# A change to a kernel

A Trainium2 kernel in raw Bass for eight cores. Each change is traced through the code before it is run; then its result is given, and at the end why.

## The inputs

The reference program's inputs, by name, type and shape, before any split over the cores:

~~~text
dense_ctx: float32 [1024, 16]
ids: int32 [1024, 39]
tbl_0: float32 [1000, 32]
tbl_1: float32 [1250, 32]
tbl_2: float32 [1000, 32]
tbl_3: float32 [1250, 32]
tbl_4: float32 [1000, 32]
tbl_5: float32 [1250, 32]
tbl_6: float32 [12500, 32]
tbl_7: float32 [1000, 32]
tbl_8: float32 [12500, 32]
tbl_9: float32 [12500, 32]
tbl_10: float32 [12500, 32]
tbl_11: float32 [125000, 32]
tbl_12: float32 [1250, 32]
tbl_13: float32 [1000, 32]
tbl_14: float32 [12500, 32]
tbl_15: float32 [125000, 32]
tbl_16: float32 [1250, 32]
tbl_17: float32 [1250, 32]
tbl_18: float32 [125000, 32]
tbl_19: float32 [12500, 32]
tbl_20: float32 [125000, 32]
tbl_21: float32 [125000, 32]
tbl_22: float32 [12500, 32]
tbl_23: float32 [12500, 32]
tbl_24: float32 [1250, 32]
tbl_25: float32 [1000, 32]
tbl_26: float32 [125000, 32]
tbl_27: float32 [12500, 32]
tbl_28: float32 [12500, 32]
tbl_29: float32 [12500, 32]
tbl_30: float32 [1000, 32]
tbl_31: float32 [1250, 32]
tbl_32: float32 [1000, 32]
tbl_33: float32 [1000, 32]
tbl_34: float32 [12500, 32]
tbl_35: float32 [1250, 32]
tbl_36: float32 [12500, 32]
tbl_37: float32 [1250, 32]
tbl_38: float32 [12500, 32]
W_top1: float32 [208, 512]
b_top1: float32 [512]
W_top2: float32 [512, 256]
b_top2: float32 [256]
W_top3: float32 [256, 1]
L0_rec_W1: float32 [1521, 128]
L0_rec_W2: float32 [2496, 128]
~~~

## The kernel

This version passes the check below.

~~~python
from contextlib import ExitStack
import numpy as np
import concourse.bass as bass
from concourse import mybir
from concourse.alu_op_type import AluOpType as ALU
F32 = mybir.dt.float32
BF16 = mybir.dt.bfloat16
U16 = mybir.dt.uint16
ACT = mybir.ActivationFunctionType
CORES = 8
B_ALL, F, D = 1024, 39, 32
B = B_ALL // CORES
K1, K2 = 128, 128
H = K1 // 2
DENSE = 16
TOP1, TOP2 = 512, 256
P = 128
Q = P // D
R = 4
BLOCK = Q * R
NBLK = B // BLOCK
NB = R * P
A = P // BLOCK
GATHERS = -(-F // A)
FPAD = GATHERS * A
PARTS = 3
PF = PARTS * FPAD
GROUPS = 3
GF = GROUPS * F
SHIFTS = [4, 3]
RIGHTS = len(SHIFTS)
LEFTS = max(SHIFTS)
CHUNKS = sum(SHIFTS)
PLANES = LEFTS + RIGHTS + 2
HALF = NB // 2
QF = Q * F
GRAM = H + F
DIAGS = 3
RUNS = 2
RRUN = R // RUNS
I2 = -(-F // 2)
KEPT_STEPS = I2
SIDE = RRUN * Q
M1, M2 = TOP1 // P, TOP2 // P
ONE = 0x3F80
ZERO_STEPS = KEPT_STEPS // GATHERS
AHEAD = 1
PIECES = [(0, GATHERS - 1), (GATHERS - 1, GATHERS)]
LAST = NBLK - 1
SPARE = FPAD - 1
MOVED = F - (GATHERS - 1) * A
assert MOVED == NBLK - 1 and SPARE == F
def partners(s):
    return sum(s < n for n in SHIFTS)
def chunk(s, p):
    return (2 * p + s) if s < 2 else (5, 6)[p] if s == 2 else 4
STEPS = [((0, 1), 0), ((0, 1), 1), ((3, 2), 0), ((2,), 1)]
LEFT_BANK = {0: 2, 1: 3, 3: 0, 2: 1}
def pair_fields(p, s):
    g, i = np.divmod(np.arange(GF), F)
    return (i + s) % F, (i + CHUNKS * g + sum(SHIFTS[:p + 1]) - 1) % F
def kept_places():
    return [(H * (i % 2), i // 2, i) for i in range(F)]
def one_hot():
    out = np.zeros((P, PLANES, P), np.uint16)
    arrays = [(np.arange(P) + s) % F for s in range(LEFTS)] + [pair_fields(p, 0)[1] for p in range(RIGHTS)]
    for n, field in enumerate(arrays):
        for part in range(PARTS):
            out[part * FPAD + field, n, np.arange(len(field))] = ONE
    out[np.arange(P), LEFTS + RIGHTS, np.arange(P)] = ONE
    out[np.arange(P), LEFTS + RIGHTS + 1, 2 * (np.arange(P) // D) + 1] = ONE
    return out
def dlrm_tower(nc, ids, table, one_hot_bits, identity, w1_pairs, w1_mirrored, w1_kept, w1_kept_mirrored,
               w2, w_top1, b_top1, w_top2, b_top2, w_top3, dense_t, out):
    with ExitStack() as ctx:
        def sb(name, shape, dt=F32):
            return ctx.enter_context(nc.sbuf_tensor(name, shape, dt))
        def pb(name, shape):
            return ctx.enter_context(nc.psum_tensor(name, shape, F32))
        def sem(name):
            return ctx.enter_context(nc.semaphore(name))
        ids_raw = sb("ids_raw", [P, NBLK + 1, GATHERS], mybir.dt.int32)
        idx = sb("idx", [P, NBLK, GATHERS], mybir.dt.int32)
        rows = sb("rows", [P, NBLK, GATHERS, D])
        xh = sb("xh", [P, NBLK, R, H + PF])
        xt = sb("xt", [PF, 2, NB], BF16)
        right = sb("right", [P, RIGHTS, NB])
        prod = sb("prod", [GF, 2, CHUNKS, NB])
        h1t = sb("h1t", [P, 2, HALF])
        xdiag = sb("xdiag", [P, DIAGS, R, Q, F])
        gh = sb("gh", [P, I2, NBLK, RUNS, SIDE])
        gx = sb("gx", [P, KEPT_STEPS, NBLK, RUNS, SIDE])
        bits = sb("bits", [P, PLANES, P], U16)
        ident = sb("ident", [P, P])
        w1s = sb("w1s", [GF, CHUNKS, H])
        w2s = sb("w2s", [P, I2, K2])
        w1k = sb("w1k", [P, KEPT_STEPS, K1 - H])
        w1k_a = sb("w1k_a", [P, KEPT_STEPS, K1 - H])
        w1k_b = sb("w1k_b", [P, KEPT_STEPS, K1 - H])
        wt1a = sb("wt1a", [K2, TOP1])
        wt1b = sb("wt1b", [H + DENSE, TOP1])
        wt2 = sb("wt2", [P, M1, TOP2])
        wt3 = sb("wt3", [P, M2])
        bt1 = sb("bt1", [P, M1])
        bt2 = sb("bt2", [P, M2])
        z2 = sb("z2", [K2, B])
        z1 = sb("z1", [H + DENSE, B])
        t1 = sb("t1", [P, M1, B])
        t2 = sb("t2", [P, M2, B])
        y = sb("y", [1, B])
        w1a = sb("w1a", [GF, CHUNKS, H])
        w1b = sb("w1b", [GF, CHUNKS, H])
        ps_pairs = pb("ps_pairs", [P, LEFTS, NB])
        ps_turn = pb("ps_turn", [P, NB])
        ps_tail = pb("ps_tail", [P, 1 + RUNS, NB])
        ps_xt = ps_turn[:].bitcast(BF16)[0:PF, 0:NB]
        high = xh[:].bitcast(BF16)[:, :, :, 2 * H + 1::2]
        picks = bits[:].bitcast(BF16)
        ident_b = picks[:, LEFTS + RIGHTS, :]
        own = bits[:, LEFTS + RIGHTS + 1, 0:2 * Q].bitcast(F32)
        NBANKS = LEFTS
        def main_of(n):
            return ps_tail[:, RUNS * (n % 2)]
        def gram_of(n):
            return ps_tail[:, n % 2:n % 2 + RUNS, 0:RRUN * QF].rearrange("j b (e i) -> j i b e", e=SIDE)
        ids_in = sem("ids_in")
        bits_in = sem("bits_in")
        w1_in = sem("w1_in")
        ident_in = sem("ident_in")
        weights_in = sem("weights_in")
        idx_ready = sem("idx_ready")
        idx_moved = sem("idx_moved")
        spare_zeroed = sem("spare_zeroed")
        gathered = [[sem(f"gathered{n}_{piece}") for piece in range(len(PIECES))] for n in range(NBLK)]
        out_done = sem("out_done")
        w1_added = sem("w1_added")
        w1_ready = sem("w1_ready")
        gx_zeroed = sem("gx_zeroed")
        w1k_ready = sem("w1k_ready")
        x_turned = sem("x_turned")
        rest_ready = sem("rest_ready")
        parts_ready = sem("parts_ready")
        xt_in_psum = sem("xt_in_psum")
        xt_ready = sem("xt_ready")
        diag_ready = sem("diag_ready")
        right_in_psum = sem("right_in_psum")
        right_ready = sem("right_ready")
        left_in_psum = sem("left_in_psum")
        prod_ready = sem("prod_ready")
        prod_used = sem("prod_used")
        h1t_ready = sem("h1t_ready")
        h1_turned = sem("h1_turned")
        h1_ready = sem("h1_ready")
        gram_full = sem("gram_full")
        gh_ready = sem("gh_ready")
        gx_ready = sem("gx_ready")
        bank_full = sem("bank_full")
        bank_read = sem("bank_read")
        block = ctx.enter_context(nc.Block())
        order = ([("sum2",), ("kept",)] + [("top1", m) for m in range(M1)] + [("top2", m) for m in range(M2)]
                 + [("top3", 0)])
        use = {what: n for n, what in enumerate(order)}
        bank = {what: ps_pairs[:, n % NBANKS] for what, n in use.items()}
        bank["kept",] = main_of(NBLK)
        fifth = [slice(n * I2 // 5, (n + 1) * I2 // 5) for n in range(5)]
        weights = ([(w1k_a[:, 0:10], w1_kept[:, 0:10]), (w1k_b[:, 0:10], w1_kept_mirrored[:, 0:10]),
                    (w1k_a[:, 10:], w1_kept[:, 10:]), (w1k_b[:, 10:], w1_kept_mirrored[:, 10:])]
                   + [(w2s[:, at], w2[:, at]) for at in fifth]
                   + [(wt1b[0:H], w_top1[0:H]), (wt1b[H:], w_top1[H + K2:]), (z1[H:], dense_t), (bt1[:], b_top1),
                      (bt2[:], b_top2), (wt3[:], w_top3), (wt1a[:], w_top1[H:H + K2]), (wt2[:, 0:2], w_top2[:, 0:2]),
                      (wt2[:, 2:], w_top2[:, 2:])])
        W_ALL = 16 * len(weights)
        FIRST, PER_BLOCK = 3, 2
        @block.sync
        def _(sp):
            sp.dma_start(ids_raw[:], ids).then_inc(ids_in, 16)
            sp.dma_start(bits[:], one_hot_bits).then_inc(bits_in, 16)
            sp.wait_ge(idx_ready, 1)
            for k in range(MOVED):
                sp.dma_start(idx[A - 1::A, k, GATHERS - 1:], idx[k::A, LAST, GATHERS - 1:]).then_inc(idx_moved, 16)
            sp.dma_start(w1a[:], w1_pairs).then_inc(w1_in, 16)
            sp.dma_start(w1b[:], w1_mirrored).then_inc(w1_in, 16)
            sp.dma_start(ident[:], identity).then_inc(ident_in, 16)
            sp.wait_ge(x_turned, len(PIECES))
            for dst, src in weights[:FIRST]:
                sp.dma_start(dst, src).then_inc(weights_in, 16)
            for n in range(NBLK):
                sp.wait_ge(right_ready, RIGHTS * n + 1)
                for dst, src in weights[FIRST + PER_BLOCK * n:FIRST + PER_BLOCK * (n + 1)]:
                    sp.dma_start(dst, src).then_inc(weights_in, 16)
        @block.gpsimd
        def _(pool):
            def gather(n, g):
                piece = next(k for k, (first, end) in enumerate(PIECES) if first <= g < end)
                nc.gpsimd.indirect_dma_start(
                    rows[:, n, g, :], None, table,
                    bass.IndirectOffsetOnAxis(ap=idx[:, n, g:g + 1], axis=0)).then_inc(gathered[n][piece], 16)
            def make_diag(n, q):
                if q == 0:
                    if n == 0:
                        pool.wait_ge(bits_in, 16)
                    if n >= DIAGS:
                        pool.wait_ge(gram_full, n - DIAGS + 1)
                    pool.wait_ge(x_turned, len(PIECES) * (n + 1))
                nc.gpsimd.tensor_scalar(xdiag[:, n % DIAGS, :, q, :], xh[:, n, :, H:GRAM], own[:, q:q + 1], None,
                                        op0=ALU.mult).then_inc(diag_ready, 1)
            def zero_gx(k):
                nc.gpsimd.memset(gx[:, k * ZERO_STEPS:(k + 1) * ZERO_STEPS], 0.0).then_inc(gx_zeroed, 1)
            pool.wait_ge(idx_ready, 1)
            for n in range(NBLK):
                for g in range(GATHERS - 1 if n == LAST else GATHERS):
                    if n == 1:
                        zero_gx(g)
                    if n == 0 and g == GATHERS - 1:
                        nc.gpsimd.memset(xh[:, LAST, :, H + SPARE:H + FPAD], 0.0).then_inc(spare_zeroed, 1)
                        pool.wait_ge(idx_moved, 16 * MOVED)
                    gather(n, g)
                if n >= AHEAD:
                    for q in range(Q):
                        make_diag(n - AHEAD, q)
            for n in range(NBLK - AHEAD, NBLK):
                for q in range(Q):
                    make_diag(n, q)
        @block.vector
        def _(dve):
            dve.wait_ge(ids_in, 16)
            nc.vector.tensor_tensor(idx[:], ids_raw[:, 0:NBLK], ids_raw[:, NBLK:].broadcast_to([P, NBLK, GATHERS]),
                                    ALU.add).then_inc(idx_ready, 1)
            dve.wait_ge(w1_in, 32)
            nc.vector.tensor_tensor(w1s[:], w1a[:], w1b[:], ALU.add).then_inc(w1_added, 1)
            dve.wait_ge(w1_added, 1)
            same = chunk(SHIFTS[0] - 1, 0)
            nc.vector.tensor_copy(w1s[0:F, same, :], w1a[0:F, same, :]).then_inc(w1_ready, 1)
            def x_part(n, part, piece):
                first, end = PIECES[piece]
                return slice(H + part * FPAD + first * A, H + part * FPAD + end * A)
            def high_half(n, part, piece):
                at = x_part(n, part, piece)
                return high[:, n, :, at.start - H:at.stop - H]
            def turn(n, piece):
                first, end = PIECES[piece]
                dve.wait_ge(gathered[n][piece], 16 * (end - first))
                nc.vector.transpose(xh[:, n, :, x_part(n, 0, piece)].rearrange("p r (g a) -> p g r a", a=A),
                                    rows[:, n, first:end].rearrange("p g (r a) -> p g r a", a=A)).then_inc(x_turned, 1)
            def split_once(n, piece, turned):
                dve.wait_ge(x_turned, turned)
                nc.vector.tensor_tensor(xh[:, n, :, x_part(n, 1, piece)], xh[:, n, :, x_part(n, 0, piece)],
                                        high_half(n, 0, piece), ALU.subtract).then_inc(rest_ready, 1)
            def split_twice(n, piece, turned):
                dve.wait_ge(rest_ready, turned)
                nc.vector.tensor_tensor(xh[:, n, :, x_part(n, 2, piece)], xh[:, n, :, x_part(n, 1, piece)],
                                        high_half(n, 1, piece), ALU.subtract).then_inc(parts_ready, 1)
            def bring(n):
                if n < LAST:
                    for piece in range(len(PIECES)):
                        turn(n, piece)
                        split_once(n, piece, len(PIECES) * n + piece + 1)
                        split_twice(n, piece, len(PIECES) * n + piece + 1)
                else:
                    turn(n, 0)
                    split_once(n, 0, len(PIECES) * (n + 1))
                    split_twice(n, 0, len(PIECES) * (n + 1))
            def bring_moved():
                dve.wait_ge(spare_zeroed, 1)
                dve.wait_ge(x_turned, len(PIECES) * LAST)
                nc.vector.tensor_copy(xh[:, LAST, :, H + F - MOVED:H + F],
                                      xh[:, 0:MOVED, :, H + SPARE].rearrange("p n r -> p r n")).then_inc(x_turned, 1)
                split_once(LAST, 1, len(PIECES) * LAST + 1)
                split_twice(LAST, 1, len(PIECES) * LAST + 1)
            def products(n, step):
                lefts, p = STEPS[step]
                if step < 2:
                    dve.wait_ge(right_ready, RIGHTS * n + step + 1)
                if step % 2 == 0:
                    dve.wait_ge(left_in_psum, LEFTS * n + 2 * (step // 2 + 1))
                if n >= 2:
                    dve.wait_ge(prod_used, len(STEPS) * (n - 2) + step + 1)
                first, count = chunk(lefts[0], p), len(lefts)
                bank0 = LEFT_BANK[lefts[0]]
                nc.vector.tensor_tensor(prod[:, n % 2, first:first + count, :], ps_pairs[0:GF, bank0:bank0 + count, :],
                                        right[0:GF, p].unsqueeze(1).broadcast_to([GF, count, NB]),
                                        ALU.mult).then_inc(prod_ready, 1)
            bring(0)
            for n in range(NBLK):
                for step in range(len(STEPS) - 1):
                    products(n, step)
                if n + 1 < NBLK:
                    bring(n + 1)
                products(n, len(STEPS) - 1)
                if n == LAST - 2:
                    bring_moved()
            dve.wait_ge(weights_in, W_ALL)
            nc.vector.tensor_tensor(w1k[:], w1k_a[:], w1k_b[:], ALU.add).then_inc(w1k_ready, 1)
            dve.wait_ge(gram_full, NBLK)
            dve.wait_ge(gh_ready, NBLK)
            for odd in range(2):
                steps = len(range(odd, F, 2))
                last = nc.vector.tensor_copy(gx[odd * H:odd * H + F, 0:steps, NBLK - 1],
                                             gram_of(NBLK - 1)[H:GRAM, odd::2])
            last.then_inc(gx_ready, 1)
        @block.scalar
        def _(act):
            def move_xt(n):
                act.wait_ge(xt_in_psum, n + 1)
                if n >= 2:
                    act.wait_ge(left_in_psum, LEFTS * (n - 1))
                nc.scalar.copy(xt[:, n % 2], ps_xt).then_inc(xt_ready, 1)
            def move_right(n, p):
                act.wait_ge(right_in_psum, RIGHTS * n + p + 1)
                nc.scalar.copy(right[0:GF, p], ps_pairs[0:GF, p]).then_inc(right_ready, 1)
            def move_h1t(n):
                act.wait_ge(prod_used, len(STEPS) * (n + 1))
                if n >= 2:
                    act.wait_ge(h1_turned, n - 1)
                nc.scalar.copy(h1t[:, n % 2, :], main_of(n)[:, 0:HALF]).then_inc(h1t_ready, 1)
            def move_h1(n):
                act.wait_ge(h1_turned, n + 1)
                dst = xh[:, n, :, 0:H].rearrange("p (b r) k -> p r b k", b=2)
                nc.scalar.copy(dst, main_of(n)[:, HALF:NB].rearrange("p (r b k) -> p r b k", r=R // 2, b=2))\
                  .then_inc(h1_ready, 1)
            def move_gh(n):
                act.wait_ge(gram_full, n + 1)
                for odd in range(2):
                    steps = len(range(odd, F, 2))
                    last = nc.scalar.copy(gh[odd * H:(odd + 1) * H, 0:steps, n], gram_of(n)[0:H, odd::2])
                last.then_inc(gh_ready, 1)
            def move_gx(n):
                if n == 0:
                    act.wait_ge(gx_zeroed, GATHERS)
                act.wait_ge(gram_full, n + 1)
                for odd in range(2):
                    steps = len(range(odd, F, 2))
                    last = nc.scalar.copy(gx[odd * H:odd * H + F, 0:steps, n], gram_of(n)[H:GRAM, odd::2])
                last.then_inc(gx_ready, 1)
            for n in range(NBLK + 1):
                if n < NBLK:
                    move_xt(n)
                if n >= 1:
                    move_h1t(n - 1)
                if n < NBLK:
                    move_right(n, 0)
                    move_right(n, 1)
                if n >= 1:
                    move_h1(n - 1)
                    move_gh(n - 1)
                if 1 <= n < NBLK:
                    move_gx(n - 1)
            def in_order(dst):
                return dst.rearrange("k (n q r) -> k n r q", q=Q, r=R)
            def as_summed(src):
                return src.rearrange("k (n r q) -> k n r q", q=Q, r=R)
            act.wait_ge(bank_full, use["sum2",] + 1)
            nc.scalar.copy(in_order(z2[:]), as_summed(bank["sum2",][:, 0:B])).then_inc(bank_read, 1)
            act.wait_ge(bank_full, use["kept",] + 1)
            for half in range(2):
                last = nc.scalar.copy(in_order(z1[0:K1 - H, half * B // 2:(half + 1) * B // 2]),
                                      as_summed(bank["kept",][half * H:(half + 1) * H, 0:B // 2]))
            last.then_inc(bank_read, 1)
            act.wait_ge(weights_in, W_ALL)
            for stage, count, dst, bias in (("top1", M1, t1, bt1), ("top2", M2, t2, bt2)):
                for m in range(count):
                    act.wait_ge(bank_full, use[stage, m] + 1)
                    nc.scalar.activation(dst[:, m, :], bank[stage, m][:, 0:B], ACT.Relu,
                                         bias=bias[:, m:m + 1]).then_inc(bank_read, 1)
            last = use["top3", 0]
            act.wait_ge(bank_full, last + 1)
            nc.scalar.copy(y[:], bank["top3", 0][0:1, 0:B]).then_inc(bank_read, 1)
            act.wait_ge(bank_read, last + 1)
            act.dma_start(out.rearrange("b o -> o b"), y[:]).then_inc(out_done, 16)
            act.wait_ge(out_done, 16)
        @block.tensor
        def _(pe):
            def turn_x(n):
                pe.wait_ge(parts_ready, len(PIECES) * (n + 1))
                if n >= 1:
                    pe.wait_ge(xt_ready, n)
                for r in range(R):
                    last = nc.tensor.transpose(ps_xt[:, r * P:(r + 1) * P], high[:, n, r], ident_b)
                last.then_inc(xt_in_psum, 1)
            def spread_right(n, p):
                if n >= 1:
                    pe.wait_ge(prod_ready, len(STEPS) * (n - 1) + 3 + p)
                nc.tensor.matmul(ps_pairs[:, p, :], picks[0:PF, LEFTS + p, :], xt[:, n % 2, :], start=True, stop=True)\
                  .then_inc(right_in_psum, 1)
            def spread_left(n, s):
                if s < 2:
                    if n >= 1:
                        pe.wait_ge(prod_ready, len(STEPS) * (n - 1) + 2)
                else:
                    pe.wait_ge(right_ready, RIGHTS * n + LEFT_BANK[s] + 1)
                nc.tensor.matmul(ps_pairs[:, LEFT_BANK[s], :], picks[0:PF, s, :], xt[:, n % 2, :], start=True, stop=True)\
                  .then_inc(left_in_psum, 1)
            def spread(n):
                pe.wait_ge(xt_ready, n + 1)
                spread_right(n, 0)
                spread_left(n, 0)
                spread_left(n, 1)
                spread_right(n, 1)
            def contract(n, s):
                if n == 0 and s == 0:
                    pe.wait_ge(w1_ready, 1)
                if n >= 2 and s == 0:
                    pe.wait_ge(gh_ready, n - 1)
                    pe.wait_ge(gx_ready, n - 1)
                pe.wait_ge(prod_ready, len(STEPS) * n + s + 1)
                for c in sorted(chunk(t, STEPS[s][1]) for t in STEPS[s][0]):
                    for half in range(2):
                        last = nc.tensor.matmul(main_of(n)[half * H:(half + 1) * H, 0:HALF], w1s[:, c, :],
                                                prod[:, n % 2, c, half * HALF:(half + 1) * HALF],
                                                start=(c == 0), stop=(c == CHUNKS - 1))
                last.then_inc(prod_used, 1)
            def turn_h1(n):
                if n == 0:
                    pe.wait_ge(ident_in, 16)
                pe.wait_ge(h1t_ready, n + 1)
                for r in range(R // 2):
                    at = slice(r * P, (r + 1) * P)
                    last = nc.tensor.transpose(main_of(n)[:, HALF:NB][:, at], h1t[:, n % 2, at], ident[:])
                last.then_inc(h1_turned, 1)
            def grams(n):
                pe.wait_ge(h1_ready, n + 1)
                pe.wait_ge(diag_ready, Q * (n + 1))
                if n >= 1:
                    pe.wait_ge(gh_ready, n)
                    pe.wait_ge(gx_ready, n)
                for k in range(RUNS):
                    for i in range(RRUN):
                        r = k * RRUN + i
                        last = nc.tensor.matmul(ps_tail[0:GRAM, n % 2 + k, i * QF:(i + 1) * QF], xh[:, n, r, 0:GRAM],
                                                xdiag[:, n % DIAGS, r].rearrange("p q i -> p (q i)"),
                                                start=True, stop=True)
                last.then_inc(gram_full, 1)
            def sum2():
                pe.wait_ge(weights_in, W_ALL)
                pe.wait_ge(gh_ready, NBLK)
                for n in range(I2):
                    of = slice(0, P if 2 * n + 1 < F else H)
                    last = nc.tensor.matmul(bank["sum2",][:, 0:B], w2s[of, n, :],
                                            gh[of, n].rearrange("k j b e -> k (j b e)"),
                                            start=(n == 0), stop=(n == I2 - 1))
                last.then_inc(bank_full, 1)
            def kept():
                pe.wait_ge(w1k_ready, 1)
                pe.wait_ge(gx_ready, NBLK)
                for n in range(KEPT_STEPS):
                    of = slice(0, F if n == KEPT_STEPS - 1 else H + F)
                    for half in range(2):
                        last = nc.tensor.matmul(bank["kept",][half * H:(half + 1) * H, 0:B // 2], w1k[of, n, :],
                                                gx[of, n, half * NBLK // 2:(half + 1) * NBLK // 2]
                                                .rearrange("k j b e -> k (j b e)"),
                                                start=(n == 0), stop=(n == KEPT_STEPS - 1))
                last.then_inc(bank_full, 1)
            def top(stage, outputs, operands):
                for k, (x, weight, made_by) in enumerate(operands):
                    pe.wait_ge(bank_read, use[made_by] + 1)
                    for m in outputs:
                        c = use[stage, m]
                        if k == 0 and c - NBANKS >= 0:
                            pe.wait_ge(bank_read, c - NBANKS + 1)
                        w = weight(m)
                        last = nc.tensor.matmul(bank[stage, m][0:w.shape[-1], 0:B], w, x[:],
                                                start=(k == 0), stop=(k == len(operands) - 1))
                        if k == len(operands) - 1:
                            last.then_inc(bank_full, 1)
            pe.wait_ge(bits_in, 16)
            for n in range(NBLK + 1):
                if n < NBLK:
                    turn_x(n)
                if n >= 1:
                    contract(n - 1, len(STEPS) - 1)
                if n < NBLK:
                    spread(n)
                if n >= 1:
                    turn_h1(n - 1)
                if n < NBLK:
                    spread_left(n, 3)
                    spread_left(n, 2)
                if n >= 1:
                    grams(n - 1)
                if n < NBLK:
                    for step in range(len(STEPS) - 1):
                        contract(n, step)
            sum2()
            kept()
            top("top1", range(M1), [(z2, lambda m: wt1a[:, m * P:(m + 1) * P], ("sum2",)),
                                    (z1, lambda m: wt1b[:, m * P:(m + 1) * P], ("kept",))])
            top("top2", range(M2), [(t1[:, k], lambda m, k=k: wt2[:, k, m * P:(m + 1) * P], ("top1", k))
                                    for k in range(M1)])
            top("top3", range(1), [(t2[:, k], lambda m, k=k: wt3[:, k:k + 1], ("top2", k)) for k in range(M2)])
def kernel(**inputs):
    from concourse import bacc
    from concourse.bass_utils import run_bass_kernel_spmd
    nc = bacc.Bacc("TRN2", target_bir_lowering=False, num_devices=1)
    per_core = [{} for _ in range(CORES)]
    def give(name, a, split=False):
        whole = None if split else np.ascontiguousarray(a)
        for core, arrays in enumerate(per_core):
            arrays[name] = np.ascontiguousarray(a[core]) if split else whole
        a = per_core[0][name]
        return nc.dram_tensor(name, a.shape, mybir.dt.from_np(a.dtype), kind="ExternalInput").ap()
    tables = [np.asarray(inputs[f"tbl_{f}"]) for f in range(F)]
    fields = np.minimum(np.arange(FPAD), F - 1)
    ids = np.asarray(inputs["ids"])[:, fields].reshape(CORES, NBLK, Q, R, GATHERS, A)
    ids = ids.transpose(0, 2, 3, 5, 1, 4).reshape(CORES, P, NBLK, GATHERS)
    start = np.concatenate([[0], np.cumsum([len(t) for t in tables])]).astype(np.int32)[fields]
    start = np.tile(start.reshape(GATHERS, A).T, (BLOCK, 1))
    ids = np.concatenate([ids, np.broadcast_to(start[None, :, None], (CORES, P, 1, GATHERS))], axis=2)
    w1 = np.asarray(inputs["L0_rec_W1"]).reshape(F, F, K1)
    forward = np.zeros((GF, CHUNKS, H), w1.dtype)
    mirrored = np.zeros((GF, CHUNKS, H), w1.dtype)
    for p in range(RIGHTS):
        for s in range(SHIFTS[p]):
            i, j = pair_fields(p, s)
            forward[:, chunk(s, p)], mirrored[:, chunk(s, p)] = w1[i, j, 0:H], w1[j, i, 0:H]
    forward[(GROUPS - 1) * F:, chunk(0, RIGHTS - 1)] = 0
    mirrored[(GROUPS - 1) * F:, chunk(0, RIGHTS - 1)] = 0
    w2 = np.asarray(inputs["L0_rec_W2"]).reshape(F, H, K2)
    w2_rows = np.zeros((P, I2, K2), w2.dtype)
    for odd in range(2):
        steps = len(range(odd, F, 2))
        w2_rows[odd * H:(odd + 1) * H, :steps] = w2[odd::2].transpose(1, 0, 2)
    kept = np.zeros((2, P, KEPT_STEPS, K1 - H), w1.dtype)
    for at, n, i in kept_places():
        kept[0, at:at + i + 1, n] = w1[i, :i + 1, H:]
        kept[1, at:at + i, n] = w1[:i, i, H:]
    out = nc.dram_tensor("out", (B, 1), F32, kind="ExternalOutput").ap()
    dlrm_tower(
        nc, give("ids", ids, split=True), give("table", np.concatenate(tables)),
        give("one_hot", one_hot()), give("identity", np.eye(P, dtype=np.float32)),
        give("w1_pairs", forward), give("w1_mirrored", mirrored),
        give("w1_kept", kept[0]), give("w1_kept_mirrored", kept[1]), give("w2", w2_rows),
        give("w_top1", np.asarray(inputs["W_top1"])),
        give("b_top1", np.asarray(inputs["b_top1"]).reshape(M1, P).T),
        give("w_top2", np.asarray(inputs["W_top2"]).reshape(M1, P, TOP2).transpose(1, 0, 2)),
        give("b_top2", np.asarray(inputs["b_top2"]).reshape(M2, P).T),
        give("w_top3", np.asarray(inputs["W_top3"]).reshape(M2, P).T),
        give("dense_t", np.asarray(inputs["dense_ctx"]).reshape(CORES, B, DENSE).transpose(0, 2, 1), split=True), out)
    results = run_bass_kernel_spmd(nc, per_core, core_ids=list(range(CORES))).results
    return np.concatenate([results[core]["out"] for core in range(CORES)], axis=0)
~~~

## The check

Each version is built for the chip and then run in the instruction-level simulator with its race detector on. The run must end, and the outputs must be finite and agree with the reference within bounds. A version can fail by a data race, a semaphore race, a deadlock, NaN or inf, wrong values, a read of memory that it has not written, or a refusal by the build. The simulator fills memory that was never written with NaN and refuses most reads of bytes that still belong to an earlier tile.

## Change 1, to the kernel above

~~~diff
--- before.py
+++ after.py
@@ -47,6 +47,7 @@
 AHEAD = 1
 PIECES = [(0, GATHERS - 1), (GATHERS - 1, GATHERS)]
 LAST = NBLK - 1
+WEIGHTS_ADDED = 3
 SPARE = FPAD - 1
 MOVED = F - (GATHERS - 1) * A
 assert MOVED == NBLK - 1 and SPARE == F
@@ -136,7 +137,10 @@
         w1_added = sem("w1_added")
         w1_ready = sem("w1_ready")
         gx_zeroed = sem("gx_zeroed")
+        w1k_in = sem("w1k_in")
         w1k_ready = sem("w1k_ready")
+        late_gh_ready = sem("late_gh_ready")
+        late_gx_ready = sem("late_gx_ready")
         x_turned = sem("x_turned")
         rest_ready = sem("rest_ready")
         parts_ready = sem("parts_ready")
@@ -169,8 +173,9 @@
                    + [(wt1b[0:H], w_top1[0:H]), (wt1b[H:], w_top1[H + K2:]), (z1[H:], dense_t), (bt1[:], b_top1),
                       (bt2[:], b_top2), (wt3[:], w_top3), (wt1a[:], w_top1[H:H + K2]), (wt2[:, 0:2], w_top2[:, 0:2]),
                       (wt2[:, 2:], w_top2[:, 2:])])
-        W_ALL = 16 * len(weights)
-        FIRST, PER_BLOCK = 3, 2
+        KEPT_LOADS = 4
+        W_ALL = 16 * (len(weights) - KEPT_LOADS)
+        FIRST, PER_BLOCK = 4, 2
         @block.sync
         def _(sp):
             sp.dma_start(ids_raw[:], ids).then_inc(ids_in, 16)
@@ -182,8 +187,8 @@
             sp.dma_start(w1b[:], w1_mirrored).then_inc(w1_in, 16)
             sp.dma_start(ident[:], identity).then_inc(ident_in, 16)
             sp.wait_ge(x_turned, len(PIECES))
-            for dst, src in weights[:FIRST]:
-                sp.dma_start(dst, src).then_inc(weights_in, 16)
+            for dst, src in weights[:KEPT_LOADS]:
+                sp.dma_start(dst, src).then_inc(w1k_in, 16)
             for n in range(NBLK):
                 sp.wait_ge(right_ready, RIGHTS * n + 1)
                 for dst, src in weights[FIRST + PER_BLOCK * n:FIRST + PER_BLOCK * (n + 1)]:
@@ -289,15 +294,18 @@
                 products(n, len(STEPS) - 1)
                 if n == LAST - 2:
                     bring_moved()
-            dve.wait_ge(weights_in, W_ALL)
-            nc.vector.tensor_tensor(w1k[:], w1k_a[:], w1k_b[:], ALU.add).then_inc(w1k_ready, 1)
-            dve.wait_ge(gram_full, NBLK)
-            dve.wait_ge(gh_ready, NBLK)
+                if n == WEIGHTS_ADDED:
+                    dve.wait_ge(w1k_in, 16 * KEPT_LOADS)
+                    nc.vector.tensor_tensor(w1k[:], w1k_a[:], w1k_b[:], ALU.add).then_inc(w1k_ready, 1)
+            dve.wait_ge(gram_full, LAST + RUNS)
             for odd in range(2):
                 steps = len(range(odd, F, 2))
-                last = nc.vector.tensor_copy(gx[odd * H:odd * H + F, 0:steps, NBLK - 1],
-                                             gram_of(NBLK - 1)[H:GRAM, odd::2])
-            last.then_inc(gx_ready, 1)
+                last = nc.vector.tensor_copy(gh[odd * H:(odd + 1) * H, 0:steps, LAST, 1], gram_of(LAST)[0:H, odd::2, 1])
+            last.then_inc(late_gh_ready, 1)
+            for odd in range(2):
+                steps = len(range(odd, F, 2))
+                last = nc.vector.tensor_copy(gx[odd * H:odd * H + F, 0:steps, LAST, 1], gram_of(LAST)[H:GRAM, odd::2, 1])
+            last.then_inc(late_gx_ready, 1)
         @block.scalar
         def _(act):
             def move_xt(n):
@@ -320,17 +328,21 @@
                   .then_inc(h1_ready, 1)
             def move_gh(n):
                 act.wait_ge(gram_full, n + 1)
+                runs = RUNS if n < LAST else 1
                 for odd in range(2):
                     steps = len(range(odd, F, 2))
-                    last = nc.scalar.copy(gh[odd * H:(odd + 1) * H, 0:steps, n], gram_of(n)[0:H, odd::2])
+                    last = nc.scalar.copy(gh[odd * H:(odd + 1) * H, 0:steps, n, 0:runs],
+                                          gram_of(n)[0:H, odd::2, 0:runs])
                 last.then_inc(gh_ready, 1)
             def move_gx(n):
                 if n == 0:
                     act.wait_ge(gx_zeroed, GATHERS)
                 act.wait_ge(gram_full, n + 1)
+                runs = RUNS if n < LAST else 1
                 for odd in range(2):
                     steps = len(range(odd, F, 2))
-                    last = nc.scalar.copy(gx[odd * H:odd * H + F, 0:steps, n], gram_of(n)[H:GRAM, odd::2])
+                    last = nc.scalar.copy(gx[odd * H:odd * H + F, 0:steps, n, 0:runs],
+                                          gram_of(n)[H:GRAM, odd::2, 0:runs])
                 last.then_inc(gx_ready, 1)
             for n in range(NBLK + 1):
                 if n < NBLK:
@@ -343,7 +355,7 @@
                 if n >= 1:
                     move_h1(n - 1)
                     move_gh(n - 1)
-                if 1 <= n < NBLK:
+                if n >= 1:
                     move_gx(n - 1)
             def in_order(dst):
                 return dst.rearrange("k (n q r) -> k n r q", q=Q, r=R)
@@ -424,6 +436,8 @@
                     pe.wait_ge(gh_ready, n)
                     pe.wait_ge(gx_ready, n)
                 for k in range(RUNS):
+                    if n == LAST and k == 1:
+                        last.then_inc(gram_full, 1)
                     for i in range(RRUN):
                         r = k * RRUN + i
                         last = nc.tensor.matmul(ps_tail[0:GRAM, n % 2 + k, i * QF:(i + 1) * QF], xh[:, n, r, 0:GRAM],
@@ -433,6 +447,7 @@
             def sum2():
                 pe.wait_ge(weights_in, W_ALL)
                 pe.wait_ge(gh_ready, NBLK)
+                pe.wait_ge(late_gh_ready, 1)
                 for n in range(I2):
                     of = slice(0, P if 2 * n + 1 < F else H)
                     last = nc.tensor.matmul(bank["sum2",][:, 0:B], w2s[of, n, :],
@@ -442,6 +457,7 @@
             def kept():
                 pe.wait_ge(w1k_ready, 1)
                 pe.wait_ge(gx_ready, NBLK)
+                pe.wait_ge(late_gx_ready, 1)
                 for n in range(KEPT_STEPS):
                     of = slice(0, F if n == KEPT_STEPS - 1 else H + F)
                     for half in range(2):
~~~

### Trace

**Step 1. Inventory.**
- H1: constant `WEIGHTS_ADDED = 3`.
- H2: semaphores `w1k_in`, `late_gh_ready`, `late_gx_ready`.
- H3: `KEPT_LOADS = 4`, `W_ALL` over the other loads, `FIRST` 3 to 4.
- H4: SP issues the first four loads onto `w1k_in`.
- H5: DVE adds `w1k` after block 3. Its tail waits `gram_full` for `LAST + RUNS` and copies run 1 of block 7 into `gh` and `gx`.
- H6: ACT `move_gh` and `move_gx` take only run 0 for block 7.
- H7: ACT calls `move_gx(7)`.
- H8: PE `grams(7)` increments `gram_full` also between its two runs.
- H9 and H10: `sum2` and `kept` each gain a late wait.

**Step 2. Load counts.** Sizes: NBLK=8, Q=R=4, P=128, F=39, H=64, I2=20, RUNS=2, RRUN=2, SIDE=8, LAST=7. `weights` has 4 w1k loads, 5 w2s pieces and 9 others, 18 in all. SP sends indices 0..3 to `w1k_in`, total 64. The loop sends [4:6] at n=0, [10:12] at n=3, [16:18] at n=6 and the empty [18:20] at n=7. That is 14 loads on `weights_in`, total 224, and `W_ALL = 16 * (18 - 4)` = 224. No load is skipped or sent twice. Every waiter on either semaphore waits for its full total, so no partial DMA count can satisfy one.

**Step 3. Can the moved add stall or read early?** At n=3 DVE does `dve.wait_ge(w1k_in, 16 * KEPT_LOADS)`. SP issues those loads after `sp.wait_ge(x_turned, len(PIECES))`, which needs 2, given by `bring(0)` before the DVE loop. SP's earlier `idx_ready` wait is also met at the start. No cycle forms. The four loads cover steps 0:10 and 10: of both `w1k_a` and `w1k_b`, so all bytes of the sum exist. `w1k` is its own tensor; its only reader, `kept`, waits `w1k_ready`. Both SBUF inputs start at partition 0, so the two-input quadrant case does not arise.

**Step 4. Does anything lose the old `weights_in` wait?** DVE's tail touches only PSUM, `gh` and `gx`, none loaded by DMA. The w2s, wt1a, wt1b, wt2, wt3 and dense readers on PE follow `pe.wait_ge(weights_in, W_ALL)` in `sum2`. ACT keeps its own wait before the biases. Closed.

**Step 5. `gram_full` values.** Blocks 0..6 give 7. In `grams(7)`, k=0 issues i=0,1; at k=1 `last` is the i=1 matmul of run 0 and takes the eighth increment. The statement after the loops marks the final matmul of run 1, giving 9. These are two different instructions. The Trainium skill's TensorE page states that matmuls complete in program order, so 8 means run 0 is complete and 9 means both. ACT's `gram_full >= 8` permits run 0 only; DVE's `LAST + RUNS` = 9 permits run 1. Pool's largest wait is 7-3+1=5, reached by ordinary blocks. Other ACT waits are n+1 for n<=6, unaffected.

**Step 6. Banks in block 7.** `gram_of(7)` is `ps_tail` banks 1 and 2; `main_of(7)` is bank 2. PE writes run 0 to bank 1 and run 1 to bank 2. After value 8, ACT reads index `0:1` of b, bank 1 alone, in `move_gh` and `move_gx`. Can ACT meet PE's run 1? No, that is bank 2. Can ACT meet DVE, now that `dve.wait_ge(gh_ready, NBLK)` is gone? DVE takes b=1, bank 2. ACT's last read of bank 2 is `move_h1(7)`, whose `h1_ready` PE waits for before either run. The PSUM rule about two readers in one bank is therefore kept.

**Step 7. Was bank 1 free for run 0?** It held run 1 of block 6. `pe.wait_ge(gh_ready, 7)` and `pe.wait_ge(gx_ready, 7)` follow ACT's moves of block 6. `gx_ready` is incremented only by ACT, eight times in block order, so 7 cannot be met by a different increment.

**Step 8. Shapes.** `gram_of` has dims j, i, b, e = [.., 39, 2, 8]. ACT for block 7: source [64, 20 or 19, 1, 8], destination `gh[.., 0:steps, 7, 0:1]` [64, 20 or 19, 1, 8]. DVE: source [64, 20 or 19, 8] and `gh[.., 7, 1]` equal. For gx, H:GRAM is 39 partitions into `odd * H` to `odd * H + F`, also 39. All are fp32, and ACT and DVE both may read PSUM. For n<7 `runs` is 2, the full old copy.

**Step 9. SBUF writes side by side.** ACT writes [.., 7, 0, :] and DVE [.., 7, 1, :], possibly at the same time: 32-byte runs, disjoint within each 512-byte step. Together they fill block 7. Is DVE's gx write ordered after Pool's memset? `gram_full` 9 follows PE's `gx_ready` waits, which follow ACT's wait on `gx_zeroed` in `move_gx(0)`. The line is `act.wait_ge(gx_zeroed, GATHERS)`, needing 5, and Pool's five `zero_gx` calls give 5.

**Step 10. Final consumers.** `sum2` waits `gh_ready` 8 (all ACT pieces) and `late_gh_ready` 1. That increment sits on DVE's second gh copy; the VectorE queue is strict FIFO, and the preceding copy is in front of it. The gx pair has the same form, with `late_gx_ready` read by `kept`. `move_gx(7)` supplies the eighth `gx_ready`, replacing DVE's former one.

`sum2` writes `ps_pairs` bank 0 while DVE may still read `ps_tail` bank 2: different banks. Its previous DVE reader, a products step, is covered by PE's `prod_ready` waits in the block-7 contractions. `kept` writes `ps_tail` bank 0, last read in block 6 and released by `gx_ready` 8.

**Step 11. Deadlock at the tail.** PE finishes `grams(7)` after `h1_ready` 8, `diag_ready` 32, `gh_ready` 7 and `gx_ready` 7. Then DVE copies on 9, ACT copies on 8, and PE enters `sum2`. ACT moves its pieces before waiting `bank_full`. DVE's tail waits for nothing from `sum2`. Three more semaphores stay under the 256 on the core, of which some are reserved.

**Step 12. Weighing.** No fault was found. The riskiest access is DVE's read of bank 2 without the `gh_ready` wait, beside ACT's read of bank 1; `dve.wait_ge(gram_full, LAST + RUNS)` and the `0:runs` slice close it. The remaining doubt is the simultaneous interleaved writes to `gh` and `gx`, which are byte-disjoint. The version is forecast to pass.

Verdict before the run: it passes the check (chance of passing: 90 in 100).

### Result

The version passed the check.

## Why change 1 passed

A near version failed with a data race:

~~~text
PsumBankConflict: PSUM bank conflict (core 0): Activation READ(ps_tail) and the earlier DVE READ(ps_tail) both use PSUM bank 7, partitions 0-31, and nothing orders them: the earlier instruction is DVE instruction #85 and engine Activation is only synchronized with DVE instructions through #84.
Prior Instruction I-461 : DVE TensorCopy wait:S[prod_used]>=32 out=[dt.float32@h1t_set+384:[[512, 128], [1, 128]]] in=[dt.float32@ps_tail_set+1152:[[1536, 128], [1, 128]]]  update:S[late_h1t_ready]++1
Current Instruction I-601 : ACT TensorCopy wait:S[h1_turned]>=6 out=[dt.float32@h1t_set+256:[[512, 128], [1, 128]]] in=[dt.float32@ps_tail_set+1024:[[1536, 128], [1, 128]]]  update:S[h1t_ready]++1
~~~

From that version to this one (the hunks that bear on the fault; 3 others are left out):

~~~diff
--- before.py
+++ after.py
@@ -300,14 +298,13 @@
                     dve.wait_ge(w1k_in, 16 * KEPT_LOADS)
                     nc.vector.tensor_tensor(w1k[:], w1k_a[:], w1k_b[:], ALU.add).then_inc(w1k_ready, 1)
-            dve.wait_ge(prod_used, len(STEPS) * NBLK)
-            nc.vector.tensor_copy(h1t[:, LAST % 2, P:], main_of(LAST)[:, P:2 * P]).then_inc(late_h1t_ready, 1)
-            dve.wait_ge(h1_turned, LAST + 2)
-            nc.vector.tensor_copy(xh[:, LAST, 1::2, 0:H],
-                                  main_of(LAST)[:, HALF + P:NB].rearrange("p (b k) -> p b k", b=2))\
-              .then_inc(late_h1_ready, 1)
-            dve.wait_ge(gram_full, NBLK)
-            odd_steps = len(range(1, F, 2))
-            nc.vector.tensor_copy(gh[H:2 * H, 0:odd_steps, LAST], gram_of(LAST)[0:H, 1::2]).then_inc(late_gh_ready, 1)
-            nc.vector.tensor_copy(gx[H:H + F, 0:odd_steps, LAST], gram_of(LAST)[H:GRAM, 1::2]).then_inc(late_gx_ready, 1)
+            dve.wait_ge(gram_full, LAST + RUNS)
+            for odd in range(2):
+                steps = len(range(odd, F, 2))
+                last = nc.vector.tensor_copy(gh[odd * H:(odd + 1) * H, 0:steps, LAST, 1], gram_of(LAST)[0:H, odd::2, 1])
+            last.then_inc(late_gh_ready, 1)
+            for odd in range(2):
+                steps = len(range(odd, F, 2))
+                last = nc.vector.tensor_copy(gx[odd * H:odd * H + F, 0:steps, LAST, 1], gram_of(LAST)[H:GRAM, odd::2, 1])
+            last.then_inc(late_gx_ready, 1)
         @block.scalar
         def _(act):
@@ -324,20 +321,17 @@
                 if n >= 2:
                     act.wait_ge(h1_turned, n - 1)
-                own_part = HALF if n < LAST else P
-                nc.scalar.copy(h1t[:, n % 2, 0:own_part], main_of(n)[:, 0:own_part]).then_inc(h1t_ready, 1)
+                nc.scalar.copy(h1t[:, n % 2, :], main_of(n)[:, 0:HALF]).then_inc(h1t_ready, 1)
             def move_h1(n):
                 act.wait_ge(h1_turned, n + 1)
-                if n < LAST:
-                    dst = xh[:, n, :, 0:H].rearrange("p (b r) k -> p r b k", b=2)
-                    nc.scalar.copy(dst, main_of(n)[:, HALF:NB].rearrange("p (r b k) -> p r b k", r=R // 2, b=2))\
-                      .then_inc(h1_ready, 1)
-                else:
-                    nc.scalar.copy(xh[:, n, 0::2, 0:H], main_of(n)[:, HALF:HALF + P].rearrange("p (b k) -> p b k", b=2))\
-                      .then_inc(h1_ready, 1)
+                dst = xh[:, n, :, 0:H].rearrange("p (b r) k -> p r b k", b=2)
+                nc.scalar.copy(dst, main_of(n)[:, HALF:NB].rearrange("p (r b k) -> p r b k", r=R // 2, b=2))\
+                  .then_inc(h1_ready, 1)
             def move_gh(n):
                 act.wait_ge(gram_full, n + 1)
-                for odd in range(2 if n < LAST else 1):
+                runs = RUNS if n < LAST else 1
+                for odd in range(2):
                     steps = len(range(odd, F, 2))
-                    last = nc.scalar.copy(gh[odd * H:(odd + 1) * H, 0:steps, n], gram_of(n)[0:H, odd::2])
+                    last = nc.scalar.copy(gh[odd * H:(odd + 1) * H, 0:steps, n, 0:runs],
+                                          gram_of(n)[0:H, odd::2, 0:runs])
                 last.then_inc(gh_ready, 1)
             def move_gx(n):
@@ -446,4 +437,6 @@
                     pe.wait_ge(gx_ready, n)
                 for k in range(RUNS):
+                    if n == LAST and k == 1:
+                        last.then_inc(gram_full, 1)
                     for i in range(RRUN):
                         r = k * RRUN + i
~~~

The likeliest place to break was the tail of block 7, where DVE and ACT both copy out of `ps_tail` with no semaphore between them. `gram_of(LAST)` covers `ps_tail` banks 1 and 2, one per run. ACT's `gram_of(n)[0:H, odd::2, 0:runs]`, with `runs` 1, reads only bank 1. DVE reads index 1 of that dimension, bank 2, after `gram_full` reaches `LAST + RUNS` = 9. ACT's own last read of bank 2 is `move_h1(LAST)`. PE waits for its `h1_ready` before either run, so DVE's wait for 9 covers it.

The near version split by columns inside one bank. DVE read `main_of(LAST)[:, P:2 * P]` (offset 1152) and ACT read `main_of(n)[:, 0:own_part]` (offset 1024). Both lie in `ps_tail` bank 2, which the message calls PSUM bank 7. Both waited for `prod_used` 32, and nothing ordered I-461 against I-601. Here ACT copies all of `main_of(n)[:, 0:HALF]` and DVE has no part in it.

The rule comes from the message and from the Trainium skill's PSUM page: two engines must not access one bank and quadrant at once, reads against reads included, even at disjoint columns.

The trace in hindsight. Step 6 decided it: it gave ACT bank 1 and DVE bank 2, and ordered ACT's last bank 2 read through `h1_ready`. Recounted: `weights_in` 14 × 16 = 224, `w1k_in` 64, `gram_full` 8 then 9, `diag_ready` 32, `gx_zeroed` 5. Step 10 let one increment cover two DVE copies on the strength of a strict FIFO queue. The pass settles that for the simulator's detector, as it does step 12's doubt about byte-disjoint writes to `gh` and `gx`. Neither was run on a chip.

To carry over. When a copy out of PSUM is shared between ScalarE and VectorE without a semaphore between them, check that the split follows bank boundaries (or at least different quadrants), and that each engine's earlier reads of the other's bank are ordered before it.
